# A change to a kernel

A Trainium2 kernel in raw Bass. Each change is traced through the code before it is run; then its result is given, and at the end why.

## The inputs

From the reference program:

~~~python
kernel_name = 'mk_flamingo_gated_d1_seqx_r4_2f8323'
~~~

The reference program's inputs, by name, type and shape:

~~~text
x: float32 [16, 128, 1024]
ctx_4096: float32 [16, 128, 1024]
g_xattn: float32 [1]
g_ffn: float32 [1]
L0_xattn_Wq: float32 [1024, 1024]
L0_xattn_bq: float32 [1024]
L0_xattn_Wk: float32 [1024, 1024]
L0_xattn_bk: float32 [1024]
L0_ffn_A_w: float32 [512, 1024]
L0_ffn_B_w: float32 [1024, 512]
L0_ffn_Wq_w: float32 [16, 1024]
L0_ffn_keys: float32 [64, 16]
~~~

## The kernel

This version passes the check below. Parts that the changes do not touch are left out, as marked.

~~~python
import concourse.bass as bass
from concourse import mybir
from contextlib import ExitStack
class SelfSync:
    def __init__(self, eng, sem):
        self.eng, self.sem, self.n = eng, sem, 0
    def restart(self):
        self.eng.sem_clear(self.sem)
        self.n = 0
    def done(self, ins):
        self.n += 1
        ins.then_inc(self.sem, 1)
        self.eng.wait_ge(self.sem, self.n)
def gated_xattn_moe(nc, x, x_t, ctx, ctx_t, smalls, ident_d, wq_d, wk_d, a_t, b_t, router_w, keys_t, out):
    f32, f32r, i32 = mybir.dt.float32, mybir.dt.float32r, mybir.dt.int32
    ALU, ACT, AX = mybir.AluOpType, mybir.ActivationFunctionType, mybir.AxisListType
    P = 128
    T, D = x.shape
    KD = D // P
    GT = 512
    NG = T // GT
    JB = GT // P
    NT = T // P
    H2 = D // 2
    NB = b_t.shape[0]
    KB = NB // P
    NE = keys_t.shape[1]
    RANK = NB // NE
    RD = keys_t.shape[0]
    ZC = NB // 2 + NE // 2
    SCALE = float(D) ** -0.5
    SCALING = 32 / 16
    EPS = 1e-5
    LOW = -3e38
    MAGIC = float(0x5F3759DF)
    x1_d = nc.dram_tensor("x1_scratch", (T, D), f32, kind="Internal").ap()
    ctx_mgr = ExitStack()
    with ctx_mgr:
        def sem(name):
            return ctx_mgr.enter_context(nc.semaphore(name))
        def persistent(name, shape, dt):
            return ctx_mgr.enter_context(nc.sbuf_tensor(name, shape, dt))
        class Region:
            def __init__(self):
                self.stack = ExitStack()
            def tensor(self, name, shape, dt):
                return self.stack.enter_context(nc.sbuf_tensor(name, shape, dt))
            def again(self):
                self.stack.close()
                self.stack = ExitStack()
        ident = persistent("ident", [P, P], f32)
# ... lines 52 to 58 left out
        uk = persistent("uk", [P, KD + 1], f32)
        kb_part = persistent("kb_part", [P, 1], f32)
        kb_junk = persistent("kb_junk", [P, KD], f32)
        c_cols = persistent("c_cols", [P, JB], f32)
# ... lines 63 to 73 left out
        gate_scale = persistent("gate_scale", [P, 4], f32)
# ... lines 75 to 78 left out
        r_1 = Region()
        wq = r_1.tensor("wq", [P, 2, KD, D], f32r)
        r_2 = Region()
# ... lines 82 to 84 left out
        r_3 = Region()
        ct = r_3.tensor("ct", [P, 2, KD, GT], f32r)
        ct_raw = r_3.tensor("ct_raw", [P, KD, GT], f32)
        r_3.again()
        bt = r_3.tensor("bt", [P, 2, KB, D], f32r)
        bt_raw1 = r_3.tensor("bt_raw1", [P, KB // 2, D], f32)
        rw = r_3.tensor("rw", [RD, D], f32)
        kt = r_3.tensor("kt", [RD, NE], f32)
        r_3.again(), r_2.again()
        cn = r_2.tensor("cn", [P, 2, D], f32r)
        at = r_2.tensor("at", [P, 2, P], f32r)
        c_bc = r_2.tensor("c_bc", [P, GT], f32)
        logits = r_2.tensor("logits", [P, 2, P], f32)
        probs = r_2.tensor("probs", [P, 2, P], f32)
        r_2.again(), r_1.again()
        gbuf = r_1.tensor("gbuf", [P, KD, GT], f32)
        xt = r_1.tensor("xt", [P, KD, GT], f32)
        x_nat = r_1.tensor("x_nat", [P, JB, D], f32)
        c_nat = r_1.tensor("c_nat", [P, JB, D], f32)
        r_1.again()
        x1_3 = r_1.tensor("x1_3", [P, D], f32)
        bt_raw0 = r_1.tensor("bt_raw0", [P, KB // 2, D], f32)
        r_1.tensor("pad_g", [P, KD * GT - 3 * D], f32)
        xn = r_1.tensor("xn", [P, D], f32)
        xnt = r_1.tensor("xnt", [P, 2, KD, P], f32r)
        zg = r_1.tensor("zg", [P, NB], f32)
        gate = r_1.tensor("gate", [P, NE], f32)
        sc = r_1.tensor("sc", [P, 4, NE], f32)
        r_1.tensor("pad_x", [P, KD * GT + JB * D - D - 2 * KD * P - NB - 5 * NE], f32)
        zgt = r_1.tensor("zgt", [P, 2, KB, P], f32r)
        r_1.again(), r_m.again()
        art = r_m.tensor("art", [P, 2, KD, 2, ZC], f32r)
        at_raw = r_m.tensor("at_raw", [P, KD, NB], f32)
        x1 = [r_m.tensor(f"x1_{i}", [P, D], f32) for i in range(3)] + [x1_3]
        r_m.again()
        ps = ctx_mgr.enter_context(nc.psum_tensor("ps", [P, 8, 512], f32))
        const_in, ident_in, rk_in = sem("const_in"), sem("ident_in"), sem("rk_in")
# ... lines 122 to 126 left out
        u_acc, v_acc = sem("u_acc"), sem("v_acc")
# ... lines 128 to 131 left out
        g_done, g_set = sem("g_done"), sem("g_set")
# ... lines 133 to 135 left out
        c_done, sc_done, cb_set = sem("c_done"), sem("sc_done"), sem("cb_set")
# ... lines 137 to 139 left out
        att_done, x1_done, x1_stats = sem("att_done"), sem("x1_done"), sem("x1_stats")
        x1_st = [sem(f"x1_st{i}") for i in range(JB)]
        a_in = [sem(f"a_in{i}") for i in range(2)]
        b_in = [sem(f"b_in{i}") for i in range(2)]
        r_done, ar_hi, ar_lo, b_hi, b_lo = (sem(n) for n in ("r_done", "ar_hi", "ar_lo", "b_hi", "b_lo"))
        x1_in = [sem(f"x1_in{i}") for i in range(4)]
        ln2_set, xn_set = sem("ln2_set"), sem("xn_set")
        xt_done, xt_hi, xt_lo = sem("xt_done"), sem("xt_hi"), sem("xt_lo")
        z_done, top_done, e_done, zg_set = sem("z_done"), sem("top_done"), sem("e_done"), sem("zg_set")
        zt_done, zt_hi, zt_lo = sem("zt_done"), sem("zt_hi"), sem("zt_lo")
        o_done, fin_set = sem("o_done"), sem("fin_set")
        out_st = [sem(f"out_st{i}") for i in range(4)]
        dve_self = sem("dve_self")
        block = ctx_mgr.enter_context(nc.Block())
# ... lines 154 to 159 left out
        def f(ap):
            return ap.bitcast(f32)
        @block.sync
        def _(sp):
# ... lines 164 to 194 left out
            def load_c(g, j):
                sp.dma_start(c_nat[:, j, :], ctx[bass.ds(g * GT + j * P, P), :]).then_inc(c_in[j], 16)
            def load_x(g, j):
                sp.dma_start(x_nat[:, j, :], x[bass.ds(g * GT + j * P, P), :]).then_inc(x_in[j], 16)
            for j in range(JB):
                load_c(0, j)
            load_xt(0)
            for h in range(2):
                sp.wait_ge(ct_lo[h], 4)
                load_ct(1, h)
            for j in range(JB):
                load_x(0, j)
            def group(g, more_ct, between=None):
                if more_ct:
                    for h in range(2):
                        sp.wait_ge(ct_lo[h], g * 4 + 8)
                        load_ct(g + 2, h)
                sp.wait_ge(sc_done, g * JB + JB)
                load_xt(g + 1)
                for j in range(JB):
                    sp.wait_ge(cn_lo, g * JB + (j + 1))
                    load_c(g + 1, j)
                    if between and j == JB - 1:
                        between()
                    sp.wait_ge(x1_done, g * JB + (j + 1))
                    sp.dma_start(x1_d[bass.ds(g * GT + j * P, P), :], x_nat[:, j, :]).then_inc(x1_st[j], 16)
                    if j >= 1:
                        sp.wait_ge(x1_st[j - 1], g * 16 + 16)
                        sp.wait_ge(x1_stats, g * JB + j)
                        load_x(g + 1, j - 1)
                sp.wait_ge(x1_st[JB - 1], g * 16 + 16)
                sp.wait_ge(x1_stats, g * JB + JB)
                load_x(g + 1, JB - 1)
            def load_x1(t, slot):
                sp.dma_start(x1[slot][:], x1_d[bass.ds(t * P, P), :]).then_inc(x1_in[slot], 16)
            def load_first_weights():
                sp.wait_ge(g_done, NG * KD)
                load_x1(0, 0)
                for h in range(2):
                    sp.dma_start(at_raw[:, 4 * h:4 * h + 4, :],
                                 a_t[h * H2:(h + 1) * H2, :].rearrange("(k p) n -> p k n", p=P))\
                        .then_inc(a_in[h], 16)
                sp.dma_start(rw[:], router_w).then_inc(rk_in, 16)
                sp.dma_start(kt[:], keys_t).then_inc(rk_in, 16)
                load_x1(1, 1)
            with sp.Fori(0, NG - 2) as g:
                group(g, True)
            group(NG - 2, False, load_first_weights)
            sp.wait_ge(sc_done, NT)
            for h, raw in enumerate((bt_raw0, bt_raw1)):
                sp.dma_start(raw[:], b_t[h * (NB // 2):(h + 1) * (NB // 2), :].rearrange("(k p) n -> p k n", p=P))\
                    .then_inc(b_in[h], 16)
            load_x1(2, 2)
            load_x1(3, 3)
            def store_out(t, u):
                sp.wait_ge(fin_set, t + 1)
                sp.dma_start(out[bass.ds(t * P, P), :], x1[u][:]).then_inc(out_st[u], 16)
            def next_tile(t, u, n):
                sp.wait_ge(out_st[u], n)
                load_x1(t + 4, u)
            for j in range(JB):
                sp.wait_ge(x1_done, (NG - 1) * JB + j + 1)
                sp.dma_start(x1_d[(NG - 1) * GT + j * P:(NG - 1) * GT + (j + 1) * P, :], x_nat[:, j, :])\
                    .then_inc(x1_st[j], 16)
                if j >= 1:
                    store_out(j - 1, j - 1)
                    next_tile(j - 1, j - 1, 16)
            for j in range(JB):
                sp.wait_ge(x1_st[j], 16 * NG)
            with sp.Fori(0, 2) as i:
                for w in range(4):
                    u = (w + 3) % 4
                    store_out(i * 4 + (w + 3), u)
                    next_tile(i * 4 + (w + 3), u, i * 16 + 16 * ((w + 3) // 4 + 1))
            store_out(NT - 5, 3)
            next_tile(NT - 5, 3, 16 * (NT // 4 - 1))
            for t in range(NT - 4, NT):
                store_out(t, t % 4)
            for u in range(4):
                sp.wait_ge(out_st[u], 16 * (NT // 4))
        @block.gpsimd
        def _(pool):
            pool.memset(ones[:], 1.0).then_inc(ones_set, 1)
            def split_ct(g, k):
                pool.wait_ge(ct_hi, g * KD + (k + 1))
                nc.gpsimd.tensor_tensor(ct[:, 1, k, :], ct_raw[:, k, :], f(ct[:, 0, k, :]), ALU.subtract)\
                    .then_inc(ct_lo[1], 1)
# ... lines 282 to 289 left out
            def split_c(g, j):
                pool.wait_ge(cn_hi, g * JB + (j + 1))
                nc.gpsimd.tensor_tensor(cn[:, 1, :], c_nat[:, j, :], f(cn[:, 0, :]), ALU.subtract)\
                    .then_inc(cn_lo, 1)
            with pool.Fori(0, NG - 1) as g:
                for k in range(KD // 2, KD):
                    split_ct(g + 1, k)
                for j in range(JB):
                    split_c(g, j)
            split_c(NG - 1, 0)
            for k in range(KB):
                raw = (bt_raw0, bt_raw1)[k // (KB // 2)]
                pool.wait_ge(b_hi, k + 1)
                nc.gpsimd.tensor_tensor(bt[:, 1, k, :], raw[:, k % (KB // 2), :], f(bt[:, 0, k, :]), ALU.subtract)\
                    .then_inc(b_lo, 1)
            for j in range(1, JB):
                split_c(NG - 1, j)
        @block.scalar
        def _(act):
            act.dma_start(small[:], smalls).then_inc(const_in, 16)
            act.dma_start(wk_raw[:, 0, :], wk_d[0:P, 0:H2]).then_inc(wk_in[0], 16)
            act.wait_ge(const_in, 16)
            nc.scalar.activation(tanh_g[:], small[:, 2 * KD:2 * KD + 2], ACT.Tanh).then_inc(tanh_done, 1)
# ... lines 313 to 333 left out
            def split_ct(g, k):
                act.wait_ge(ct_in[k // 4], g * 16 + 16)
                nc.scalar.activation(ct[:, 0, k, :], ct_raw[:, k, :], ACT.Copy).then_inc(ct_hi, 1)
# ... lines 337 to 352 left out
            def exp(g, j):
                act.wait_ge(max_done, g * JB + (j + 1))
                nc.scalar.activation(probs[:, j % 2, :], logits[:, j % 2, :], ACT.Exp,
                                     bias=neg_max[:, j % 2:j % 2 + 1], scale=SCALE,
                                     accum_out=row_sum[:, j % 2:j % 2 + 1]).then_inc(exp_done, 1)
            def split_at(g, j):
                act.wait_ge(at_done, g * JB + (j + 1))
                nc.scalar.activation(at[:, 0, :], ps[:, 7, j * P:(j + 1) * P], ACT.Copy).then_inc(at_hi, 1)
            def split_c(g, j):
                act.wait_ge(c_in[j], g * 16 + 16)
                if j > 0:
                    act.wait_ge(att_done, g * JB + j)
                nc.scalar.activation(cn[:, 0, :], c_nat[:, j, :], ACT.Copy).then_inc(cn_hi, 1)
            def group_head(g):
                act.wait_ge(sc_done, g * JB + JB)
                nc.scalar.activation(c_bc[:], ps[:, 3, :], ACT.Identity, bias=uk[:, KD:KD + 1]).then_inc(cb_set, 1)
                split_c(g, 0)
                exp(g, 0)
            with act.Fori(0, NG - 1) as g:
                act.wait_ge(g_done, g * KD + KD)
                for k in range(KD):
                    split_ct(g + 1, k)
                group_head(g)
                for j in range(JB):
                    evac_g(g + 1, 2 * j)
                    split_at(g, j)
# ... lines 379 to 382 left out
                        split_c(g, j + 1)
            def split_a(k):
                act.wait_ge(a_in[k // 4], 16)
                for kk in (k, k + 1):
                    last = nc.scalar.activation(art[:, 0, kk, :, 0:NB // 2],
                                                at_raw[:, kk, :].rearrange("p (c n) -> p c n", c=2), ACT.Copy)
                last.then_inc(ar_hi, 1)
            def split_b(k):
                h = k // (KB // 2)
                act.wait_ge(b_in[h], 16)
                nc.scalar.activation(bt[:, 0, k, :], (bt_raw0, bt_raw1)[h][:, k % (KB // 2), :], ACT.Copy)\
                    .then_inc(b_hi, 1)
            def normalize(t, u, n):
                act.wait_ge(x1_in[u], n)
                nc.scalar.activation(xn[:], x1[u][:], ACT.Identity, bias=ln2[:, 1, bass.ds(t, 1)],
                                     scale=ln2[:, 0, bass.ds(t, 1)]).then_inc(xn_set, 1)
            def split_xt(s):
                for h in range(2):
                    act.wait_ge(xt_done, s * 2 + (h + 1))
                    nc.scalar.activation(xnt[:, 0, 4 * h:4 * h + 4, :].rearrange("p k t -> p (k t)"),
                                         ps[:, 2 + h, :], ACT.Copy).then_inc(xt_hi, 1)
            def split_zt(s):
                act.wait_ge(zt_done, s + 1)
                nc.scalar.activation(zgt[:, 0, :, :].rearrange("p k t -> p (k t)"), ps[:, 4, :], ACT.Copy)\
                    .then_inc(zt_hi, 1)
            def exp_top(s):
                act.wait_ge(top_done, s + 1)
                nc.scalar.activation(sc[:, 3, :], sc[:, 0, :], ACT.Exp, bias=neg_top[:]).then_inc(e_done, 1)
            last_g = NG - 1
            act.wait_ge(ln2_set, NG - 1)
            group_head(last_g)
            normalize(0, 0, 16)
            split_a(0)
            split_xt(0)
            split_at(last_g, 0)
            for k in range(2, KD, 2):
                split_a(k)
            act.wait_ge(r_done, 1)
            nc.scalar.activation(art[:, 0, :, :, NB // 2:ZC],
                                 ps[:, 1, :].rearrange("p (k c e) -> p k c e", k=KD, c=2), ACT.Copy)\
                .then_inc(ar_hi, 1)
            exp(last_g, 1)
            for s in range(JB):
                if s >= 1:
                    split_zt(s - 1)
                    split_at(last_g, s)
                    if s + 1 < JB:
                        exp(last_g, s + 1)
                normalize(s + 1, (s + 1) % 4, 16 * ((s + 1) // 4 + 1))
                if s == 0:
                    for k in range(KB):
                        split_b(k)
                if s + 1 < JB:
                    split_c(last_g, s + 1)
                exp_top(s)
                split_xt(s + 1)
            def tile(s, u, n):
                split_zt(s - 1)
                normalize(s + 1, u, n)
                exp_top(s)
                split_xt(s + 1)
            with act.Fori(0, 2) as i:
                for w in range(4):
                    if w == 3:
                        act.wait_ge(ln2_set, i + 3)
                    tile(i * 4 + (w + 4), (w + 1) % 4, i * 16 + 16 * ((w + 5) // 4 + 1))
            for s in range(NT - 4, NT - 1):
                tile(s, (s + 1) % 4, 16 * ((s + 1) // 4 + 1))
            split_zt(NT - 2)
            exp_top(NT - 1)
            split_zt(NT - 1)
        @block.vector
        def _(dve):
            own = SelfSync(dve, dve_self)
            def tt(out_, a, b, op):
                return nc.vector.tensor_tensor(out_, a, b, op)
            def row_stats(src, to=mv[:]):
                nc.vector.bn_stats(bn[:, 0:6], src[:, 0:H2])
                own.done(nc.vector.bn_stats(bn[:, 6:12], src[:, H2:D]))
# ... lines 462 to 523 left out
            def split_ct(g, k):
                dve.wait_ge(ct_hi, g * KD + (k + 1))
                tt(ct[:, 1, k, :], ct_raw[:, k, :], f(ct[:, 0, k, :]), ALU.subtract).then_inc(ct_lo[0], 1)
# ... lines 527 to 544 left out
            def softmax_head(g, j):
                dve.wait_ge(x_in[j], g * 16 + 16)
                own.done(row_stats(x_nat[:, j, :]))
                rstd_of(mv[:, 1:2], 1)
                if j == 0:
                    dve.wait_ge(cb_set, g + 1)
                if j >= 2:
                    dve.wait_ge(exp_done, g * JB + (j - 1))
                own.done(nc.vector.scalar_tensor_tensor(
                    logits[:, j % 2, :], ps[:, 7, j * P:(j + 1) * P], rstd,
                    c_bc[:, j * P:(j + 1) * P], ALU.mult, ALU.add))
                own.done(nc.vector.tensor_reduce(row_max[:], logits[:, j % 2, :], AX.X, ALU.max))
                nc.vector.tensor_scalar(neg_max[:, j % 2:j % 2 + 1], row_max[:], -SCALE, None, ALU.mult)\
                    .then_inc(max_done, 1)
            def split_at(g, j):
                dve.wait_ge(at_hi, g * JB + (j + 1))
                tt(at[:, 1, :], ps[:, 7, j * P:(j + 1) * P], f(at[:, 0, :]), ALU.subtract).then_inc(at_lo, 1)
                own.done(nc.vector.reciprocal(att_scale[:, 0:1], row_sum[:, j % 2:j % 2 + 1]))
                own.done(tt(att_scale[:, 1:2], att_scale[:, 0:1], tanh_g[:, 0:1], ALU.mult))
            def add_attended(g, j, bank):
                dve.wait_ge(att_done, g * JB + (j + 1))
                xj = x_nat[:, j, :].rearrange("p (h n) -> p h n", h=2)
                nc.vector.scalar_tensor_tensor(xj, ps[:, bank:bank + 2, :], att_scale[:, 1:2], xj,
                                               ALU.mult, ALU.add).then_inc(x1_done, 1)
                dve.wait_ge(x1_done, g * JB + (j + 1))
                row_stats(x_nat[:, j, :], mv2[:, j, :]).then_inc(x1_stats, 1)
                dve.wait_ge(x1_stats, g * JB + (j + 1))
            def group_norms(g):
                rstd_of(mv2[:, :, 1], JB)
                nc.vector.tensor_copy(ln2[:, 0, bass.ds(g * JB, JB)], rs[:, 0, :])
                nc.vector.scalar_tensor_tensor(ln2[:, 1, bass.ds(g * JB, JB)], mv2[:, :, 0], -1.0, rs[:, 0, :],
                                               ALU.mult, ALU.mult).then_inc(ln2_set, 1)
                dve.wait_ge(ln2_set, g + 1)
# ... lines 578 to 592 left out
                group_norms(g)
            own.restart()
            def split_a(k):
                dve.wait_ge(ar_hi, k // 2 + 1)
                for kk in (k, k + 1):
                    last = tt(art[:, 1, kk, :, 0:NB // 2], at_raw[:, kk, :].rearrange("p (c n) -> p c n", c=2),
                              f(art[:, 0, kk, :, 0:NB // 2]), ALU.subtract)
                last.then_inc(ar_lo, 1)
            def split_xt(s):
                for h in range(2):
                    dve.wait_ge(xt_hi, s * 2 + (h + 1))
                    tt(xnt[:, 1, 4 * h:4 * h + 4, :].rearrange("p k t -> p (k t)"), ps[:, 2 + h, :],
                       f(xnt[:, 0, 4 * h:4 * h + 4, :]).rearrange("p k t -> p (k t)"), ALU.subtract)\
                        .then_inc(xt_lo, 1)
            def split_zt(s):
                dve.wait_ge(zt_hi, s + 1)
                tt(zgt[:, 1, :, :].rearrange("p k t -> p (k t)"), ps[:, 4, :],
                   f(zgt[:, 0, :, :]).rearrange("p k t -> p (k t)"), ALU.subtract).then_inc(zt_lo, 1)
            def gates(s, u):
                dve.wait_ge(z_done, s + 1)
                own.done(nc.vector.tensor_copy(sc[:, 0, :].rearrange("p (c e) -> p c e", c=2),
                                               ps[:, 0:2, NB // 2:ZC]))
                own.done(nc.vector.max(top8[:, 0:8], sc[:, 0, :]))
                nc.vector.tensor_scalar(neg_top[:], top8[:, 0:1], -1.0, None, ALU.mult).then_inc(top_done, 1)
                own.done(nc.vector.match_replace(sc[:, 1, :], top8[:, 0:8], sc[:, 0, :], LOW))
                own.done(nc.vector.max(top8[:, 8:16], sc[:, 1, :]))
                own.done(nc.vector.match_replace(sc[:, 2, :], top8[:, 8:16], sc[:, 1, :], LOW))
                dve.wait_ge(e_done, s + 1)
                own.done(nc.vector.scalar_tensor_tensor(gate[:], sc[:, 2, :], LOW, sc[:, 3, :], ALU.is_equal,
                                                        ALU.mult, accum_out=gate_sum[:, 0:1]))
                nc.vector.tensor_tensor(
                    zg[:].rearrange("p (c e r) -> p c e r", c=2, r=RANK),
                    ps[:, 0:2, 0:NB // 2].rearrange("p c (e r) -> p c e r", r=RANK),
                    gate[:].rearrange("p (c e) -> p c e", c=2).unsqueeze(3).to_broadcast([P, 2, NE // 2, RANK]),
                    ALU.mult).then_inc(zg_set, 1)
                own.done(nc.vector.reciprocal(gate_sum[:, 1:2], gate_sum[:, 0:1]))
                own.done(nc.vector.scalar_tensor_tensor(gate_scale[:, u:u + 1], gate_sum[:, 1:2], SCALING,
                                                        tanh_g[:, 1:2], ALU.mult, ALU.mult))
            def finish(s, u):
                dve.wait_ge(o_done, s + 1)
                xu = x1[u][:].rearrange("p (h n) -> p h n", h=2)
                nc.vector.scalar_tensor_tensor(xu, ps[:, 5:7, :], gate_scale[:, u:u + 1], xu, ALU.mult, ALU.add)\
                    .then_inc(fin_set, 1)
            last_g = NG - 1
            softmax_head(last_g, 0)
            split_a(0)
            split_xt(0)
            split_at(last_g, 0)
            for k in range(2, KD, 2):
                split_a(k)
            dve.wait_ge(ar_hi, KD // 2 + 1)
            tt(art[:, 1, :, :, NB // 2:ZC], ps[:, 1, :].rearrange("p (k c e) -> p k c e", k=KD, c=2),
               f(art[:, 0, :, :, NB // 2:ZC]), ALU.subtract).then_inc(ar_lo, 1)
            softmax_head(last_g, 1)
            for s in range(JB):
                if s >= 1:
                    split_zt(s - 1)
                    split_at(last_g, s)
                    if s + 1 < JB:
                        softmax_head(last_g, s + 1)
                add_attended(last_g, s, 2)
                gates(s, s % 4)
                split_xt(s + 1)
                if s >= 1:
                    finish(s - 1, (s - 1) % 4)
            group_norms(last_g)
            def tile(s, u):
                split_zt(s - 1)
                gates(s, u)
                split_xt(s + 1)
                finish(s - 1, (u - 1) % 4)
            with dve.Fori(0, 2) as i:
                own.restart()
                for w in range(4):
                    tile(i * 4 + (w + 4), w)
            own.restart()
            for s in range(NT - 4, NT - 1):
                tile(s, s % 4)
            split_zt(NT - 2)
            gates(NT - 1, 3)
            finish(NT - 2, 2)
            split_zt(NT - 1)
            finish(NT - 1, 3)
        @block.tensor
        def _(pe):
            HILO = ((0, 0), (0, 1), (1, 0))
# ... lines 679 to 728 left out
            def scores(g):
                pe.wait_ge(xt_in, g * 16 + 16)
                pe.wait_ge(g_set, g * KD + KD)
                for j in range(JB):
                    cols = slice(j * P, (j + 1) * P)
                    for k in range(KD):
                        nc.tensor.matmul(ps[:, 7, cols], xt[:, k, cols], gbuf[:, k, cols],
                                         start=(k == 0), stop=(k == KD - 1))
                    pe.wait_ge(c_done, g * JB + (j + 1))
                    nc.tensor.matmul(ps[:, 3, cols], c_cols[:, j:j + 1].to_broadcast([P, P]), ident[:],
                                     start=True, stop=True).then_inc(sc_done, 1)
            def transpose_probs(g, j):
                pe.wait_ge(exp_done, g * JB + (j + 1))
                nc.tensor.transpose(ps[:, 7, j * P:(j + 1) * P], probs[:, j % 2, :], ident[:]).then_inc(at_done, 1)
            def attend(g, j, bank):
                pe.wait_ge(at_lo, g * JB + (j + 1))
                pe.wait_ge(cn_lo, g * JB + (j + 1))
                for h in range(2):
                    for q, (a, c) in enumerate(HILO):
                        last = nc.tensor.matmul(ps[:, bank + h, :], at[:, a, :], cn[:, c, h * H2:(h + 1) * H2],
                                                start=(q == 0), stop=(q == 2))
                last.then_inc(att_done, 1)
            with pe.Fori(0, NG - 1) as g:
                scores(g)
                g_chunk(g + 1, 0)
                for j in range(JB):
                    transpose_probs(g, j)
                    g_chunk(g + 1, 2 * j + 1)
                    if j > 0:
                        pe.wait_ge(x1_done, g * JB + j)
                    attend(g, j, 5)
                    if j + 1 < JB:
                        g_chunk(g + 1, 2 * j + 2)
            scores(NG - 1)
            pe.wait_ge(rk_in, 32)
            for k in range(KD):
                last = nc.tensor.matmul(ps[:, 1, k * NE:(k + 1) * NE], rw[:, k * P:(k + 1) * P], kt[:],
                                        start=True, stop=True)
            last.then_inc(r_done, 1)
            def transpose_x(s):
                pe.wait_ge(xn_set, s + 1)
                for h in range(2):
                    for k in range(4):
                        c = 4 * h + k
                        last = nc.tensor.transpose(ps[:, 2 + h, k * P:(k + 1) * P], xn[:, c * P:(c + 1) * P], ident[:])
                    last.then_inc(xt_done, 1)
            def experts_in(s, ks=range(KD), first=False):
                for k in ks:
                    if k % 4 == 0:
                        pe.wait_ge(xt_lo, s * 2 + (k // 4 + 1))
                    if first and k == 0:
                        pe.wait_ge(ar_lo, KD // 2 + 1)
                    for q, (a, c) in enumerate(HILO):
                        for h in range(2):
                            last = nc.tensor.matmul(ps[:, h, 0:ZC], xnt[:, a, k, :], art[:, c, k, h, :],
                                                    start=(k == 0 and q == 0), stop=(k == KD - 1 and q == 2))
                if ks[-1] == KD - 1:
                    last.then_inc(z_done, 1)
            def transpose_z(s):
                pe.wait_ge(zg_set, s + 1)
                for k in range(KB):
                    last = nc.tensor.transpose(ps[:, 4, k * P:(k + 1) * P], zg[:, k * P:(k + 1) * P], ident[:])
                last.then_inc(zt_done, 1)
            def experts_out(s, first=False):
                pe.wait_ge(zt_lo, s + 1)
                if first:
                    pe.wait_ge(b_lo, KB)
                else:
                    pe.wait_ge(fin_set, s)
                for k in range(KB):
                    for q, (a, c) in enumerate(HILO):
                        for h in range(2):
                            last = nc.tensor.matmul(ps[:, 5 + h, :], zgt[:, a, k, :], bt[:, c, k, h * H2:(h + 1) * H2],
                                                    start=(k == 0 and q == 0), stop=(k == KB - 1 and q == 2))
                last.then_inc(o_done, 1)
            last_g = NG - 1
            transpose_x(0)
            transpose_probs(last_g, 0)
            for s in range(JB):
                experts_in(s, range(KD // 2), first=(s == 0))
                pe.wait_ge(xt_lo, s * 2 + 2)
                attend(last_g, s, 2)
                experts_in(s, range(KD // 2, KD))
                pe.wait_ge(x1_done, last_g * JB + s + 1)
                transpose_x(s + 1)
                if s >= 1:
                    experts_out(s - 1, first=(s == 1))
                if s + 1 < JB:
                    transpose_probs(last_g, s + 1)
                transpose_z(s)
            with pe.Fori(JB, NT - 1) as s:
                experts_in(s)
                transpose_x(s + 1)
                experts_out(s - 1)
                transpose_z(s)
            experts_in(NT - 1)
            experts_out(NT - 2)
            transpose_z(NT - 1)
            experts_out(NT - 1)
def kernel(x, ctx_4096, g_xattn, g_ffn, L0_xattn_Wq, L0_xattn_bq, L0_xattn_Wk, L0_xattn_bk,
           L0_ffn_A_w, L0_ffn_B_w, L0_ffn_Wq_w, L0_ffn_keys):
    import numpy as np
    import concourse.bacc as bacc
    from concourse.bass_utils import run_bass_kernel_spmd
    B, S, D = x.shape
    x2, c2 = np.reshape(x, (B * S, D)), np.reshape(ctx_4096, (B * S, D))
    def columns(v):
        return np.reshape(v, (-1, 128)).T
# ... lines 837 to 846 left out
    args = [nc.dram_tensor(f"in_{k}", v.shape, mybir.dt.from_np(v.dtype), kind="ExternalInput").ap()
            for k, v in arrays.items()]
    out = nc.dram_tensor("out_x", (B * S, D), mybir.dt.float32, kind="ExternalOutput").ap()
# ... lines 850 to 853 left out
~~~

## The check

Each version is built for the chip and then run in the instruction-level simulator with its race detector on. The run must end, and the outputs must be finite and agree with the reference within bounds. A version can fail by a data race, a semaphore race, a deadlock, NaN or inf, wrong values, a read of memory that it has not written, or a refusal by the build. The simulator fills memory that was never written with NaN and refuses most reads of bytes that still belong to an earlier tile. The race detector takes semaphore waits and drains, with what follows from them, as order. Queue order serves between TensorE's matmuls and transposes, except in the row-tile case below; on another engine it does not order a compute instruction's write after an earlier compute instruction's read, whatever the distance. It also counts as data races, when nothing orders them, two engines on one PSUM bank and 32-partition quadrant, reads included; two matmuls from different row tiles of one tiling mode into one bank and quadrant; and two Pool instructions in which different Q7 cores both read or both write the same 16 partitions, the cores being counted from each operand's start partition. A wait on an engine's compute instruction covers its earlier compute instructions. Most reads of SBUF or PSUM bytes last written under another tensor's name are refused, padding included.

## Change 1, to the kernel above

~~~diff
--- before.py
+++ after.py
@@ -87,30 +87,27 @@
         ct_raw = r_3.tensor("ct_raw", [P, KD, GT], f32)
         r_3.again()
         bt = r_3.tensor("bt", [P, 2, KB, D], f32r)
-        bt_raw1 = r_3.tensor("bt_raw1", [P, KB // 2, D], f32)
-        rw = r_3.tensor("rw", [RD, D], f32)
-        kt = r_3.tensor("kt", [RD, NE], f32)
+        xn = r_3.tensor("xn", [P, D], f32)
+        xnt = r_3.tensor("xnt", [P, 2, KD, P], f32r)
+        x1_3 = r_3.tensor("x1_3", [P, D], f32)
         r_3.again(), r_2.again()
         cn = r_2.tensor("cn", [P, 2, D], f32r)
         at = r_2.tensor("at", [P, 2, P], f32r)
         c_bc = r_2.tensor("c_bc", [P, GT], f32)
         logits = r_2.tensor("logits", [P, 2, P], f32)
         probs = r_2.tensor("probs", [P, 2, P], f32)
+        rw = r_2.tensor("rw", [RD, D], f32)
+        kt = r_2.tensor("kt", [RD, NE], f32)
         r_2.again(), r_1.again()
         gbuf = r_1.tensor("gbuf", [P, KD, GT], f32)
         xt = r_1.tensor("xt", [P, KD, GT], f32)
         x_nat = r_1.tensor("x_nat", [P, JB, D], f32)
         c_nat = r_1.tensor("c_nat", [P, JB, D], f32)
         r_1.again()
-        x1_3 = r_1.tensor("x1_3", [P, D], f32)
-        bt_raw0 = r_1.tensor("bt_raw0", [P, KB // 2, D], f32)
-        r_1.tensor("pad_g", [P, KD * GT - 3 * D], f32)
-        xn = r_1.tensor("xn", [P, D], f32)
-        xnt = r_1.tensor("xnt", [P, 2, KD, P], f32r)
+        bt_raw = r_1.tensor("bt_raw", [P, KB, D], f32)
         zg = r_1.tensor("zg", [P, NB], f32)
         gate = r_1.tensor("gate", [P, NE], f32)
         sc = r_1.tensor("sc", [P, 4, NE], f32)
-        r_1.tensor("pad_x", [P, KD * GT + JB * D - D - 2 * KD * P - NB - 5 * NE], f32)
         zgt = r_1.tensor("zgt", [P, 2, KB, P], f32r)
         r_1.again(), r_m.again()
         art = r_m.tensor("art", [P, 2, KD, 2, ZC], f32r)
@@ -141,13 +138,16 @@
         x1_st = [sem(f"x1_st{i}") for i in range(JB)]
         a_in = [sem(f"a_in{i}") for i in range(2)]
         b_in = [sem(f"b_in{i}") for i in range(2)]
-        r_done, ar_hi, ar_lo, b_hi, b_lo = (sem(n) for n in ("r_done", "ar_hi", "ar_lo", "b_hi", "b_lo"))
+        r_done, ar_hi, ar_lo, ar_pool, b_hi, b_lo = (
+            sem(n) for n in ("r_done", "ar_hi", "ar_lo", "ar_pool", "b_hi", "b_lo"))
+        POOL_A = (2, 5, 7)
+        DVE_A = tuple(k for k in range(KD) if k not in POOL_A)
         x1_in = [sem(f"x1_in{i}") for i in range(4)]
         ln2_set, xn_set = sem("ln2_set"), sem("xn_set")
         xt_done, xt_hi, xt_lo = sem("xt_done"), sem("xt_hi"), sem("xt_lo")
         z_done, top_done, e_done, zg_set = sem("z_done"), sem("top_done"), sem("e_done"), sem("zg_set")
         zt_done, zt_hi, zt_lo = sem("zt_done"), sem("zt_hi"), sem("zt_lo")
-        o_done, fin_set = sem("o_done"), sem("fin_set")
+        o_done, fin_set, last_o, last_fin = sem("o_done"), sem("fin_set"), sem("last_o"), sem("last_fin")
         out_st = [sem(f"out_st{i}") for i in range(4)]
         dve_self = sem("dve_self")
         block = ctx_mgr.enter_context(nc.Block())
@@ -199,6 +199,9 @@
             for j in range(JB):
                 load_c(0, j)
             load_xt(0)
+            sp.wait_ge(v_acc, 2 * KD)
+            sp.dma_start(rw[:], router_w).then_inc(rk_in, 16)
+            sp.dma_start(kt[:], keys_t).then_inc(rk_in, 16)
             for h in range(2):
                 sp.wait_ge(ct_lo[h], 4)
                 load_ct(1, h)
@@ -229,20 +232,19 @@
                 sp.dma_start(x1[slot][:], x1_d[bass.ds(t * P, P), :]).then_inc(x1_in[slot], 16)
             def load_first_weights():
                 sp.wait_ge(g_done, NG * KD)
-                load_x1(0, 0)
                 for h in range(2):
+                    if h == 1:
+                        load_x1(0, 0)
                     sp.dma_start(at_raw[:, 4 * h:4 * h + 4, :],
                                  a_t[h * H2:(h + 1) * H2, :].rearrange("(k p) n -> p k n", p=P))\
                         .then_inc(a_in[h], 16)
-                sp.dma_start(rw[:], router_w).then_inc(rk_in, 16)
-                sp.dma_start(kt[:], keys_t).then_inc(rk_in, 16)
                 load_x1(1, 1)
             with sp.Fori(0, NG - 2) as g:
                 group(g, True)
             group(NG - 2, False, load_first_weights)
             sp.wait_ge(sc_done, NT)
-            for h, raw in enumerate((bt_raw0, bt_raw1)):
-                sp.dma_start(raw[:], b_t[h * (NB // 2):(h + 1) * (NB // 2), :].rearrange("(k p) n -> p k n", p=P))\
+            for h in range(2):
+                sp.dma_start(bt_raw[:, h * (KB // 2):(h + 1) * (KB // 2), :], b_t[h * (NB // 2):(h + 1) * (NB // 2), :].rearrange("(k p) n -> p k n", p=P))\
                     .then_inc(b_in[h], 16)
             load_x1(2, 2)
             load_x1(3, 3)
@@ -256,22 +258,22 @@
                 sp.wait_ge(x1_done, (NG - 1) * JB + j + 1)
                 sp.dma_start(x1_d[(NG - 1) * GT + j * P:(NG - 1) * GT + (j + 1) * P, :], x_nat[:, j, :])\
                     .then_inc(x1_st[j], 16)
-                if j >= 1:
-                    store_out(j - 1, j - 1)
-                    next_tile(j - 1, j - 1, 16)
+                store_out(j, j)
+                next_tile(j, j, 16)
             for j in range(JB):
                 sp.wait_ge(x1_st[j], 16 * NG)
             with sp.Fori(0, 2) as i:
                 for w in range(4):
-                    u = (w + 3) % 4
-                    store_out(i * 4 + (w + 3), u)
-                    next_tile(i * 4 + (w + 3), u, i * 16 + 16 * ((w + 3) // 4 + 1))
-            store_out(NT - 5, 3)
-            next_tile(NT - 5, 3, 16 * (NT // 4 - 1))
-            for t in range(NT - 4, NT):
+                    store_out(i * 4 + (w + 4), w)
+                    next_tile(i * 4 + (w + 4), w, i * 16 + 32)
+            for t in range(NT - 4, NT - 1):
                 store_out(t, t % 4)
+            for h in range(2):
+                sp.wait_ge(last_fin, h + 1)
+                cols = slice(h * H2, (h + 1) * H2)
+                sp.dma_start(out[(NT - 1) * P:NT * P, cols], x1[3][:, cols]).then_inc(out_st[3], 16)
             for u in range(4):
-                sp.wait_ge(out_st[u], 16 * (NT // 4))
+                sp.wait_ge(out_st[u], 16 * (NT // 4 + (u == 3)))
         @block.gpsimd
         def _(pool):
             pool.memset(ones[:], 1.0).then_inc(ones_set, 1)
@@ -296,11 +298,15 @@
                     split_ct(g + 1, k)
                 for j in range(JB):
                     split_c(g, j)
+            for k in POOL_A:
+                pool.wait_ge(ar_hi, k + 2)
+                nc.gpsimd.tensor_tensor(art[:, 1, k, :, 0:NB // 2],
+                                        at_raw[:, k, :].rearrange("p (c n) -> p c n", c=2),
+                                        f(art[:, 0, k, :, 0:NB // 2]), ALU.subtract).then_inc(ar_pool, 1)
             split_c(NG - 1, 0)
             for k in range(KB):
-                raw = (bt_raw0, bt_raw1)[k // (KB // 2)]
                 pool.wait_ge(b_hi, k + 1)
-                nc.gpsimd.tensor_tensor(bt[:, 1, k, :], raw[:, k % (KB // 2), :], f(bt[:, 0, k, :]), ALU.subtract)\
+                nc.gpsimd.tensor_tensor(bt[:, 1, k, :], bt_raw[:, k, :], f(bt[:, 0, k, :]), ALU.subtract)\
                     .then_inc(b_lo, 1)
             for j in range(1, JB):
                 split_c(NG - 1, j)
@@ -363,16 +369,16 @@
                 if j > 0:
                     act.wait_ge(att_done, g * JB + j)
                 nc.scalar.activation(cn[:, 0, :], c_nat[:, j, :], ACT.Copy).then_inc(cn_hi, 1)
-            def group_head(g):
+            def evac_c(g):
                 act.wait_ge(sc_done, g * JB + JB)
-                nc.scalar.activation(c_bc[:], ps[:, 3, :], ACT.Identity, bias=uk[:, KD:KD + 1]).then_inc(cb_set, 1)
-                split_c(g, 0)
-                exp(g, 0)
+                nc.scalar.activation(c_bc[:], ps[:, 4, :], ACT.Identity, bias=uk[:, KD:KD + 1]).then_inc(cb_set, 1)
             with act.Fori(0, NG - 1) as g:
                 act.wait_ge(g_done, g * KD + KD)
                 for k in range(KD):
                     split_ct(g + 1, k)
-                group_head(g)
+                evac_c(g)
+                split_c(g, 0)
+                exp(g, 0)
                 for j in range(JB):
                     evac_g(g + 1, 2 * j)
                     split_at(g, j)
@@ -383,15 +389,11 @@
                         split_c(g, j + 1)
             def split_a(k):
                 act.wait_ge(a_in[k // 4], 16)
-                for kk in (k, k + 1):
-                    last = nc.scalar.activation(art[:, 0, kk, :, 0:NB // 2],
-                                                at_raw[:, kk, :].rearrange("p (c n) -> p c n", c=2), ACT.Copy)
-                last.then_inc(ar_hi, 1)
+                nc.scalar.activation(art[:, 0, k, :, 0:NB // 2], at_raw[:, k, :].rearrange("p (c n) -> p c n", c=2),
+                                     ACT.Copy).then_inc(ar_hi, 1)
             def split_b(k):
-                h = k // (KB // 2)
-                act.wait_ge(b_in[h], 16)
-                nc.scalar.activation(bt[:, 0, k, :], (bt_raw0, bt_raw1)[h][:, k % (KB // 2), :], ACT.Copy)\
-                    .then_inc(b_hi, 1)
+                act.wait_ge(b_in[k // (KB // 2)], 16)
+                nc.scalar.activation(bt[:, 0, k, :], bt_raw[:, k, :], ACT.Copy).then_inc(b_hi, 1)
             def normalize(t, u, n):
                 act.wait_ge(x1_in[u], n)
                 nc.scalar.activation(xn[:], x1[u][:], ACT.Identity, bias=ln2[:, 1, bass.ds(t, 1)],
@@ -409,31 +411,35 @@
                 act.wait_ge(top_done, s + 1)
                 nc.scalar.activation(sc[:, 3, :], sc[:, 0, :], ACT.Exp, bias=neg_top[:]).then_inc(e_done, 1)
             last_g = NG - 1
-            act.wait_ge(ln2_set, NG - 1)
-            group_head(last_g)
-            normalize(0, 0, 16)
-            split_a(0)
-            split_xt(0)
-            split_at(last_g, 0)
-            for k in range(2, KD, 2):
-                split_a(k)
             act.wait_ge(r_done, 1)
             nc.scalar.activation(art[:, 0, :, :, NB // 2:ZC],
                                  ps[:, 1, :].rearrange("p (k c e) -> p k c e", k=KD, c=2), ACT.Copy)\
                 .then_inc(ar_hi, 1)
-            exp(last_g, 1)
-            for s in range(JB):
-                if s >= 1:
-                    split_zt(s - 1)
-                    split_at(last_g, s)
-                    if s + 1 < JB:
-                        exp(last_g, s + 1)
+            for k in range(KD // 2):
+                split_a(k)
+            act.wait_ge(ln2_set, NG - 1)
+            normalize(0, 0, 16)
+            evac_c(last_g)
+            for k in range(KD // 2, KD):
+                if k == KD // 2 + 1:
+                    split_xt(0)
+                split_a(k)
+            split_c(last_g, 0)
+            normalize(1, 1, 16)
+            exp(last_g, 0)
+            for k in range(KB):
+                split_b(k)
+            exp_top(0)
+            split_xt(1)
+            for s in range(1, JB + 1):
+                j = s - 1
+                split_zt(s - 1)
+                split_at(last_g, j)
+                if j + 1 < JB:
+                    exp(last_g, j + 1)
                 normalize(s + 1, (s + 1) % 4, 16 * ((s + 1) // 4 + 1))
-                if s == 0:
-                    for k in range(KB):
-                        split_b(k)
-                if s + 1 < JB:
-                    split_c(last_g, s + 1)
+                if j + 1 < JB:
+                    split_c(last_g, j + 1)
                 exp_top(s)
                 split_xt(s + 1)
             def tile(s, u, n):
@@ -443,10 +449,10 @@
                 split_xt(s + 1)
             with act.Fori(0, 2) as i:
                 for w in range(4):
-                    if w == 3:
+                    if w == 2:
                         act.wait_ge(ln2_set, i + 3)
-                    tile(i * 4 + (w + 4), (w + 1) % 4, i * 16 + 16 * ((w + 5) // 4 + 1))
-            for s in range(NT - 4, NT - 1):
+                    tile(i * 4 + (w + 5), (w + 2) % 4, i * 16 + 16 * ((w + 6) // 4 + 1))
+            for s in range(NT - 3, NT - 1):
                 tile(s, (s + 1) % 4, 16 * ((s + 1) // 4 + 1))
             split_zt(NT - 2)
             exp_top(NT - 1)
@@ -593,11 +599,9 @@
                 group_norms(g)
             own.restart()
             def split_a(k):
-                dve.wait_ge(ar_hi, k // 2 + 1)
-                for kk in (k, k + 1):
-                    last = tt(art[:, 1, kk, :, 0:NB // 2], at_raw[:, kk, :].rearrange("p (c n) -> p c n", c=2),
-                              f(art[:, 0, kk, :, 0:NB // 2]), ALU.subtract)
-                last.then_inc(ar_lo, 1)
+                dve.wait_ge(ar_hi, k + 2)
+                tt(art[:, 1, k, :, 0:NB // 2], at_raw[:, k, :].rearrange("p (c n) -> p c n", c=2),
+                   f(art[:, 0, k, :, 0:NB // 2]), ALU.subtract).then_inc(ar_lo, 1)
             def split_xt(s):
                 for h in range(2):
                     dve.wait_ge(xt_hi, s * 2 + (h + 1))
@@ -634,27 +638,26 @@
                 nc.vector.scalar_tensor_tensor(xu, ps[:, 5:7, :], gate_scale[:, u:u + 1], xu, ALU.mult, ALU.add)\
                     .then_inc(fin_set, 1)
             last_g = NG - 1
-            softmax_head(last_g, 0)
-            split_a(0)
-            split_xt(0)
-            split_at(last_g, 0)
-            for k in range(2, KD, 2):
-                split_a(k)
-            dve.wait_ge(ar_hi, KD // 2 + 1)
+            dve.wait_ge(ar_hi, 1)
             tt(art[:, 1, :, :, NB // 2:ZC], ps[:, 1, :].rearrange("p (k c e) -> p k c e", k=KD, c=2),
                f(art[:, 0, :, :, NB // 2:ZC]), ALU.subtract).then_inc(ar_lo, 1)
-            softmax_head(last_g, 1)
-            for s in range(JB):
-                if s >= 1:
-                    split_zt(s - 1)
-                    split_at(last_g, s)
-                    if s + 1 < JB:
-                        softmax_head(last_g, s + 1)
-                add_attended(last_g, s, 2)
+            for k in DVE_A:
+                if k == DVE_A[4]:
+                    split_xt(0)
+                split_a(k)
+            softmax_head(last_g, 0)
+            gates(0, 0)
+            split_xt(1)
+            for s in range(1, JB + 1):
+                j = s - 1
+                split_zt(s - 1)
+                split_at(last_g, j)
+                if j + 1 < JB:
+                    softmax_head(last_g, j + 1)
+                add_attended(last_g, j, 2)
                 gates(s, s % 4)
                 split_xt(s + 1)
-                if s >= 1:
-                    finish(s - 1, (s - 1) % 4)
+                finish(s - 1, (s - 1) % 4)
             group_norms(last_g)
             def tile(s, u):
                 split_zt(s - 1)
@@ -664,15 +667,19 @@
             with dve.Fori(0, 2) as i:
                 own.restart()
                 for w in range(4):
-                    tile(i * 4 + (w + 4), w)
+                    tile(i * 4 + (w + 5), (w + 1) % 4)
             own.restart()
-            for s in range(NT - 4, NT - 1):
+            for s in range(NT - 3, NT - 1):
                 tile(s, s % 4)
             split_zt(NT - 2)
             gates(NT - 1, 3)
+            split_zt(NT - 1)
             finish(NT - 2, 2)
-            split_zt(NT - 1)
-            finish(NT - 1, 3)
+            for h in range(2):
+                dve.wait_ge(last_o, h + 1)
+                cols = slice(h * H2, (h + 1) * H2)
+                nc.vector.scalar_tensor_tensor(x1[3][:, cols], ps[:, 5 + h, :], gate_scale[:, 3:4], x1[3][:, cols],
+                                               ALU.mult, ALU.add).then_inc(last_fin, 1)
         @block.tensor
         def _(pe):
             HILO = ((0, 0), (0, 1), (1, 0))
@@ -735,7 +742,7 @@
                         nc.tensor.matmul(ps[:, 7, cols], xt[:, k, cols], gbuf[:, k, cols],
                                          start=(k == 0), stop=(k == KD - 1))
                     pe.wait_ge(c_done, g * JB + (j + 1))
-                    nc.tensor.matmul(ps[:, 3, cols], c_cols[:, j:j + 1].to_broadcast([P, P]), ident[:],
+                    nc.tensor.matmul(ps[:, 4, cols], c_cols[:, j:j + 1].to_broadcast([P, P]), ident[:],
                                      start=True, stop=True).then_inc(sc_done, 1)
             def transpose_probs(g, j):
                 pe.wait_ge(exp_done, g * JB + (j + 1))
@@ -759,12 +766,13 @@
                     attend(g, j, 5)
                     if j + 1 < JB:
                         g_chunk(g + 1, 2 * j + 2)
-            scores(NG - 1)
             pe.wait_ge(rk_in, 32)
+            pe.wait_ge(g_set, NG * KD)
             for k in range(KD):
                 last = nc.tensor.matmul(ps[:, 1, k * NE:(k + 1) * NE], rw[:, k * P:(k + 1) * P], kt[:],
                                         start=True, stop=True)
             last.then_inc(r_done, 1)
+            scores(NG - 1)
             def transpose_x(s):
                 pe.wait_ge(xn_set, s + 1)
                 for h in range(2):
@@ -776,8 +784,11 @@
                 for k in ks:
                     if k % 4 == 0:
                         pe.wait_ge(xt_lo, s * 2 + (k // 4 + 1))
-                    if first and k == 0:
-                        pe.wait_ge(ar_lo, KD // 2 + 1)
+                    if first:
+                        if k in POOL_A:
+                            pe.wait_ge(ar_pool, POOL_A.index(k) + 1)
+                        else:
+                            pe.wait_ge(ar_lo, DVE_A.index(k) + 2)
                     for q, (a, c) in enumerate(HILO):
                         for h in range(2):
                             last = nc.tensor.matmul(ps[:, h, 0:ZC], xnt[:, a, k, :], art[:, c, k, h, :],
@@ -789,42 +800,55 @@
                 for k in range(KB):
                     last = nc.tensor.transpose(ps[:, 4, k * P:(k + 1) * P], zg[:, k * P:(k + 1) * P], ident[:])
                 last.then_inc(zt_done, 1)
-            def experts_out(s, first=False):
-                pe.wait_ge(zt_lo, s + 1)
-                if first:
-                    pe.wait_ge(b_lo, KB)
-                else:
-                    pe.wait_ge(fin_set, s)
-                for k in range(KB):
+            def experts_out(s, ks=range(KB), first=False):
+                if ks[0] == 0:
+                    pe.wait_ge(zt_lo, s + 1)
+                    if first:
+                        pe.wait_ge(b_lo, KB)
+                    else:
+                        pe.wait_ge(fin_set, s)
+                for k in ks:
                     for q, (a, c) in enumerate(HILO):
                         for h in range(2):
                             last = nc.tensor.matmul(ps[:, 5 + h, :], zgt[:, a, k, :], bt[:, c, k, h * H2:(h + 1) * H2],
                                                     start=(k == 0 and q == 0), stop=(k == KB - 1 and q == 2))
-                last.then_inc(o_done, 1)
+                if ks[-1] == KB - 1:
+                    last.then_inc(o_done, 1)
             last_g = NG - 1
             transpose_x(0)
+            experts_in(0, first=True)
+            transpose_x(1)
             transpose_probs(last_g, 0)
-            for s in range(JB):
-                experts_in(s, range(KD // 2), first=(s == 0))
+            transpose_z(0)
+            for s in range(1, JB + 1):
+                j = s - 1
+                experts_in(s, range(KD // 2))
                 pe.wait_ge(xt_lo, s * 2 + 2)
-                attend(last_g, s, 2)
+                attend(last_g, j, 2)
                 experts_in(s, range(KD // 2, KD))
-                pe.wait_ge(x1_done, last_g * JB + s + 1)
+                pe.wait_ge(x1_done, last_g * JB + j + 1)
                 transpose_x(s + 1)
-                if s >= 1:
-                    experts_out(s - 1, first=(s == 1))
-                if s + 1 < JB:
-                    transpose_probs(last_g, s + 1)
+                experts_out(s - 1, first=(s == 1))
+                if j + 1 < JB:
+                    transpose_probs(last_g, j + 1)
                 transpose_z(s)
-            with pe.Fori(JB, NT - 1) as s:
+            with pe.Fori(JB + 1, NT - 1) as s:
                 experts_in(s)
                 transpose_x(s + 1)
                 experts_out(s - 1)
                 transpose_z(s)
             experts_in(NT - 1)
-            experts_out(NT - 2)
+            experts_out(NT - 2, range(KB - 1))
             transpose_z(NT - 1)
-            experts_out(NT - 1)
+            experts_out(NT - 2, range(KB - 1, KB))
+            pe.wait_ge(zt_lo, NT)
+            pe.wait_ge(fin_set, NT - 1)
+            for h in range(2):
+                for k in range(KB):
+                    for q, (a, c) in enumerate(HILO):
+                        last = nc.tensor.matmul(ps[:, 5 + h, :], zgt[:, a, k, :], bt[:, c, k, h * H2:(h + 1) * H2],
+                                                start=(k == 0 and q == 0), stop=(k == KB - 1 and q == 2))
+                last.then_inc(last_o, 1)
 def kernel(x, ctx_4096, g_xattn, g_ffn, L0_xattn_Wq, L0_xattn_bq, L0_xattn_Wk, L0_xattn_bk,
            L0_ffn_A_w, L0_ffn_B_w, L0_ffn_Wq_w, L0_ffn_keys):
     import numpy as np
~~~

### Trace

1. The hunks in order.
- Allocation: `xn`, `xnt`, `x1_3` move to `r_3`; `rw`, `kt` to `r_2`; `bt_raw` joins two halves in `r_1`; both pads go, so `zg`, `gate`, `sc`, `zgt` follow `bt_raw`.
- Semaphores: `ar_pool`, `last_o`, `last_fin` are new; `POOL_A = (2, 5, 7)`, hence `DVE_A = (0, 1, 3, 4, 6)`.
- SP: `rw`/`kt` load early after `v_acc`; stores shift by one tile; the last tile is stored in two halves.
- Pool: three `art` low parts, `bt_raw`.
- ACT: `evac_c` from bank 4, `split_a` per k, router evacuation first, main loop shifted to s=1..JB.
- DVE: the same shift; `split_zt(NT - 1)` moves before `finish(NT - 2, 2)`; the last finish is in halves.
- PE: c row in bank 4, router before `scores(NG - 1)`, `experts_out` takes `ks`, and the tail splits `experts_out(NT - 2)` around `transpose_z(NT - 1)`.

2. Sizes. `KD` = 8, `JB` = 4, and `ps[:, 4, :]` against `(k t)` gives `KB` = 4, `NB` = 512; `NE` = 64. The loops give `NT` = 16, `NG` = 4. Does `r_3` fit its old extent? `ct` + `ct_raw` = 32768 + 16384 = 49152 bytes; `bt` + `xn` + `xnt` + `x1_3` = 32768 + 4096 + 8192 + 4096 = 49152. Equal. In `r_1`, `bt_raw` takes 16384 (over `gbuf`), and the rest is 2048 + 256 + 1024 + 4096 = 7424 over `xt`'s 16384. `r_2` becomes 13312 + 4352 = 17664; its first tenants are left out, so that total cannot be compared.

3. Do the new aliases clobber live data? `bt_raw` is loaded after `sp.wait_ge(sc_done, NT)`, when PE has finished reading `gbuf`. `zg` and `sc` are first written by DVE after `z_done` 1, behind `scores(3)` on PE. `xn` is written after ACT's `r_done`, which follows all `g_chunk` calls; the waits inside those are left out. `rw` is read under its own name after `rk_in` 32, the full total of two DMAs.

4. Does the new start-up order deadlock? ACT: `r_done`, router part gives `ar_hi` 1, k=0..3 give 2..5, `normalize(0)`, `evac_c`, k=4 gives 6, `split_xt(0)`, k=5..7 give 7..9. PE issues router, `scores(3)`, `transpose_x(0)`; the last needs only `xn_set` 1, so `split_xt(0)` proceeds. DVE takes k=0,1,3,4 with waits 2,3,5,6, then `split_xt(0)`, then k=6 with 8. Pool waits 4,7,9. PE's first `experts_in` waits `ar_lo` 2,3,4,5,6 (router plus five) and `ar_pool` 1,2,3. All counts are reached. Pool's operands are SBUF, with a dtype split like its existing ones.

5. Is bank 4 safe for the c row? ACT reads it in `evac_c(3)`; `transpose_z(0)` rewrites it after `zg_set` 1, which needs `e_done` 1, issued on ACT after `evac_c`. The banks of `g_chunk` are left out, so use by it is not decided here. Bank 1: `experts_in(0)` follows `ar_lo` 2, after DVE's read, itself after `ar_hi` 1.

6. First trip, s=1, j=0. PE `experts_in(1, 0..3)` waits `xt_lo` 3, then `xt_lo` 4, so `attend` into banks 2 and 3 follows DVE's reads. `at_lo` 13 comes from DVE after ACT's `split_at`; `cn_lo` 13 from Pool after POOL_A. DVE adds and gives `x1_done` 13; `transpose_x(2)` follows. `experts_out(0)` waits `zt_lo` 1 and `b_lo` 4; Pool raises `b_lo` to 4 before `split_c(3, 1)`. `transpose_z(1)` comes after all of `experts_out(0)`, which matters for `zgt`: ACT's next `split_zt(1)` waits `zt_done` 2, so it overwrites `zgt` only when PE has read tile 0's copy. The single-buffered `zgt` is protected purely by this PE order.

7. Middle and late trips. ACT's Fori covers s=5..12; at w=2 it normalizes tile `i*4+8`, needing `ln2_set` `i+3`, as waited. For i=0, w=0: tile 6, slot 2, count 32. SP stores 4..7 and 8..11 with `out_st` 32 and 48. Slot 3 ends at 48 + 32 = 80 = 16 * 5. The DVE tail s=13,14 and the PE Fori s=5..14 agree. In the PE Fori, `experts_out(s - 1)` precedes `transpose_z(s)`, so step 6's protection persists.

8. Does the PE tail keep that protection? The new order is:
`experts_out(NT - 2, range(KB - 1))`
`transpose_z(NT - 1)`
`experts_out(NT - 2, range(KB - 1, KB))`.
Inside `transpose_z`, `last.then_inc(zt_done, 1)` brings `zt_done` to 16 when the transposes complete. The three products for k=3 per bank come later and read `zgt[:, a, 3, :]` of tile 14.

9. Who writes `zgt` then? ACT's tail is `split_zt(NT - 2)`, `exp_top(NT - 1)`, `split_zt(NT - 1)`. The last waits `act.wait_ge(zt_done, s + 1)`, that is 16, and writes `zgt[:, 0, :, :]` whole, k=3 included. `zgt` is `[P, 2, KB, P]`: one copy. After `zt_done` 16, PE's six k=3 matmuls for tile 14 and ACT's write to the same bytes are both enabled.

10. Might something else order them? ACT waits on nothing from PE later than `zt_done` 16; `o_done` 15, raised after k=3, is waited on only by DVE. DVE's `split_zt(NT - 1)`, now before `finish(NT - 2, 2)`, waits only `zt_hi` 16 and writes `zgt[:, 1, :, :]`. The removed order placed that write after `o_done` 15; now it too is unordered with the k=3 reads of `zgt[:, 1, 3, :]`. The Trainium skill says matmuls complete in program order, so `zt_done` 16 covers only earlier PE work, and that engines run independently unless a semaphore joins them. Nothing closes this.

11. Is the rest of the tail sound? The final per-half products wait `zt_lo` 16 and `fin_set` 15, so banks 5 and 6 are free of `finish(14)`. For half 1, DVE reads bank 5 while PE writes bank 6: distinct banks. `last_o` 1, 2 and `last_fin` 1, 2 match.

12. Weighing. No earlier printed step breaks or deadlocks; hidden bank and space facts remain open. The `zgt` overwrite is unordered on every schedule, because the increment stands before the reads in PE's own stream. The forecast is a data race between PE's k=3 products of tile 14 and ACT's `split_zt(15)` (DVE's low-part write likewise). Wrong values could also follow, but the race report should come first.

Verdict before the run: it fails with a data race (chance of passing: 4 in 100).

### Result

The version failed with a data race.

~~~text
RaceCondition: Single-core race (core 0)
WRITE(zgt) without proper synchronization with prior op READ(zgt) which is PE instruction #2755, but this WRITE is only synchronized with PE instructions through #2751.
Prior Instruction I-3930 :  PE Matmult out=[dt.float32@ps_set+3072:[[4096, 128], [1, 512]]] in=[dt.float32r@bt_set+7680:[[8192, 128], [1, 512]], dt.float32r@zgt_set+384:[[1024, 128], [1, 128]]] start_tensor_calc=False stop_tensor_calc=False tile_size=(128, 128) tile_position=(0, 0) 
Current Instruction I-1068 : ACT Activation wait:S[zt_done]>=16 out=[dt.float32r@zgt_set:[[1024, 128], [1, 512]]] in=[dt.float32@ps_set+2048:[[4096, 128], [1, 512]], 0, 1, 0] func=ActivationFunctionType.Copy  update:S[zt_hi]++1
~~~

## Trying a fix

Steps 8 to 10 found this: PE #2755 is a k=3 product of tile 14 reading `zgt`, I-1068 is ACT's `split_zt(NT - 1)`, and `zt_done` 16 covers PE only through #2751. A wait on `o_done` 15 covers all six reads and keeps the interleaved PE tail.

~~~diff
--- before.py
+++ after.py
@@ -457,4 +457,5 @@
             split_zt(NT - 2)
             exp_top(NT - 1)
+            act.wait_ge(o_done, NT - 1)
             split_zt(NT - 1)
         @block.vector
~~~

`experts_out(0)` to `experts_out(14)` raise `o_done` to exactly 15, the last time after the k=3 reads. ACT then writes behind them, and DVE's low part follows through `zt_hi` 16. The k=3 products need nothing from `split_zt(15)`, so no cycle of waits arises. No space changes. The remaining risk is a fault in the final half products or stores that the stop hid; their printed counts of 2, 2 and 80 agree. Chance of passing: 93 in 100.

The patched version passed the check.

The pass shows that no fault is left under this check; the patched version was not run on a chip. The wait cures the fault: ACT writes after all six reads, and DVE follows through `zt_hi` 16. It gives up the overlap of ACT's and DVE's tile-15 writes with the k=3 products, but keeps the early transposes. Putting all of `experts_out(NT - 2)` before `transpose_z(NT - 1)` would also cure it, at the cost of the split.

## Why change 1 failed

The deciding rule is the check's: semaphore waits and drains, with what follows from them, give the order between engines, and a wait on an engine's compute instruction covers that instruction and its earlier compute instructions, not its later ones. Before the change, all of `experts_out(NT - 2)` stood ahead of `transpose_z(NT - 1)`, so the increment covered every read.

A chip is exposed too: the Trainium skill's overview calls unsynchronised concurrent access to the same memory a real hazard.

The trace in hindsight. Steps 8 to 10 decided it, and their conclusion holds. Two statements on the way are too broad. Step 6's "purely" holds for ACT's write only: DVE's write to `zgt[:, 1]` there also follows the `o_done` wait in `finish`. In step 9 only four of the six k=3 products read the bytes that ACT writes; the other two read `zgt[:, 1]`. Neither changes the verdict.

Step 2 left the `r_2` total open, step 3 rested on left-out waits in `g_chunk`, and step 5 left that function's banks undecided. The patched version keeps those parts and passes, so they hold under this check. Step 10's second race, DVE's write to `zgt[:, 1]`, was not reported by the failing run.

To carry over. When a semaphore-raising instruction is moved ahead of part of the work that reads a buffer, its increment no longer covers the reads that now come after it. Check that the next write to those bytes is ordered after the remaining reads by some other wait or drain, directly or through other engines; without one it races.
